# A change to a kernel

A Trainium2 kernel in raw Bass. Each change is traced through the code before it is run; then its result is given, and at the end why.

## The inputs

From the reference program:

~~~python
kernel_name = 'mk_adaln_ffn_d2_seqx_r8_7a10b1'
~~~

The reference program's inputs, by name, type and shape:

~~~text
x: float32 [128, 32, 128]
cond_8: float32 [128, 8]
L0_cond_W_base: float32 [128, 128]
L0_cond_b_base: float32 [128]
L0_cond_As: float32 [8, 16, 128]
L0_cond_Bs: float32 [8, 128, 16]
L0_ffn_weight: float32 [128, 128]
L0_ffn_gamma: float32 [128]
L0_ffn_beta: float32 [128]
L1_cond_skill_gate: float32 [8, 128, 512]
L1_cond_skill_up: float32 [8, 128, 512]
L1_cond_skill_down: float32 [8, 512, 128]
L1_cond_shared_gate: float32 [128, 512]
L1_cond_shared_up: float32 [128, 512]
L1_cond_shared_down: float32 [512, 128]
L1_ffn_w_gate: float32 [384, 128]
L1_ffn_w_up: float32 [384, 128]
L1_ffn_w_down: float32 [128, 384]
~~~

## The kernel

This version passes the check below. Parts that the changes do not touch are left out, as marked.

~~~python
from contextlib import ExitStack
import concourse.bass as bass
from concourse import mybir
F32 = mybir.dt.float32
F32R = mybir.dt.float32r
BF16 = mybir.dt.bfloat16
I32 = mybir.dt.int32
I16 = mybir.dt.int16
U16 = mybir.dt.uint16
U32 = mybir.dt.uint32
ALU = mybir.AluOpType
ACT = mybir.ActivationFunctionType
X = mybir.AxisListType.X
ADD, SUB, MUL = ALU.add, ALU.subtract, ALU.mult
RMAX = bass.bass_isa.ReduceOp.max
T = 32
E = 8
NT = 70
NSLOT = 288
CH = 18
RM = 12582912.0
EARLY = 3
class Queue:
    def __init__(self, sem):
        self.sem, self.n, self.items = sem, 0, []
    def do(self, fn, *waits, sig=True):
        self.n += bool(sig)
        self.items.append((waits, fn, self.sem if sig else None, 1))
        return (self.sem, self.n)
    def dma(self, fn, sem, count, *waits):
        self.items.append((waits, fn, sem, 16))
        return (sem, 16 * count)
    def wait(self, *waits):
        self.items.append((waits, None, None, 0))
    def emit(self, eng):
        seen = {}
        for waits, fn, sem, by in self.items:
            for s, v in waits:
                if v > seen.get(s.name, 0):
                    eng.wait_ge(s, v)
                    seen[s.name] = v
            if fn is not None:
                ins = fn(eng)
                if sem is not None:
                    ins.then_inc(sem, by)
def program(nc, x, cond, Wb, bb, As, Bs, fw, gamma, beta, sg, su, sd, hg, hu, hd, wg, wu, wd, out):
    ctx = ExitStack()
    with ctx:
        base = 16512
        off = [base]
        def at(name, shape, dt, o=None):
            n = 2 if dt in (BF16, I16, U16) else 4
            for d in shape[1:]:
                n *= d
            n = (n + 31) // 32 * 32
            if o is None:
                o = off[0]
                off[0] += n
            assert o + n <= 229344, (name, o + n)
            return nc.alloc_sbuf_tensor_at(name, shape, dt, offset=o)
        def sem(name):
            return ctx.enter_context(nc.semaphore(name))
        ps = ctx.enter_context(nc.psum_tensor("ps", [128, 4096], F32))
        bank = [ps[:, 512 * i:512 * i + 512] for i in range(8)]
        X1h = at("X1h", [128, T, 128], F32R)
        X1l = at("X1l", [128, T, 128], F32R)
        identF = at("identF", [128, 128], F32)
        identR = at("identR", [128, 128], F32R)
        WQ = at("WQ", [128, 9, 128], F32)
        Pm = at("Pm", [128, NSLOT], F32R)
        S = at("S", [128, 192], F32)
# ... lines 72 to 77 left out
        WD = at("WD", [128, 2, E * 512], F32R)
        RB = off[0]
        xin = at("xin", [128, T, 128], F32)
        xnT = at("xnT", [128, T * 128], F32)
        xTh = at("xTh", [128, 3, 512], F32R)
        xTl = at("xTl", [128, 3, 512], F32R)
        hs = at("hs", [128, 2, 512], F32)
        sq = at("sq", [128, 2, 512], F32)
        wbr = at("wbr", [128, 128], F32)
        asr = at("asr", [128, 128], F32)
        bsr = at("bsr", [128, 128], F32)
        w2r = at("w2r", [128, 128], F32)
        fwr = at("fwr", [128, 128], F32)
        tneg = at("tneg", [128, 128], F32)
        tpos = at("tpos", [128, 128], F32)
        tsc = at("tsc", [128, 128], F32)
        ones = at("ones", [128, 128], F32)
        tri = at("tri", [128, 128], F32)
        ctr = at("ctr", [128, 128], F32)
        iof = at("iof", [128, NSLOT], F32)
        tmpP = at("tmpP", [128, NSLOT], F32)
        ioi = at("ioi", [128, NSLOT], I32, RB + 30720)
        etF = at("etF", [1, 72], F32)
        ST = at("ST", [128, 2, 8], F32)
        KC = at("KC", [128, 8], F32)
        stg = at("stg", [128, 4, 512], F32)
        WbTh = at("WbTh", [128, 128], F32R)
        WbTl = at("WbTl", [128, 128], F32R)
        AsTh = at("AsTh", [128, 128], F32R)
        AsTl = at("AsTl", [128, 128], F32R)
        BT = at("BT", [128, 128], F32)
        w2T = at("w2T", [128, 128], F32)
# ... lines 110 to 112 left out
        XW = CH * 128
# ... lines 114 to 123 left out
        SD = at("SD", [128, 2, 512], F32R, o + 67584)
        C = at("C", [128, T, 128], F32, R1)
# ... lines 126 to 132 left out
        U = at("U", [128, 3, 4096], F32, R1 + 49152)
        G = at("G", [128, 3, 4096], F32, RB)
# ... lines 135 to 143 left out
        UF = at("UF", [128, 6, 1024], F32, R1 + 73728)
# ... lines 145 to 147 left out
        yscr = nc.dram_tensor("yscr", (4 * NT, 4096), F32, kind="Internal").ap()
        pe, act, dve, pool, sp = (Queue(sem(n)) for n in ("s_pe", "s_act", "s_dve", "s_pool", "s_sp"))
        def tr(o_, i_, id_):
            return lambda e: e.transpose(o_, i_, id_)
        def mm(o_, l, r, start, stop):
            return lambda e: e.matmul(o_, l, r, start=start, stop=stop, skip_group_check=True)
        def cp(o_, i_):
            return lambda e: e.tensor_copy(o_, i_)
        def acp(o_, i_, func=ACT.Copy, **kw):
            return lambda e: e.activation(o_, i_, func, **kw)
        def tt(o_, a, b, op):
            return lambda e: e.tensor_tensor(o_, a, b, op)
        def ts(o_, a, s1, s2, op0, op1=ALU.bypass):
            return lambda e: e.tensor_scalar(o_, a, s1, s2, op0, op1)
        def stt(o_, a, s, b, op0, op1):
            return lambda e: e.scalar_tensor_tensor(out=o_, in0=a, scalar=s, in1=b, op0=op0, op1=op1)
        def red(o_, i_, op, absv=False):
            return lambda e: e.tensor_reduce(o_, i_, X, op, apply_absolute_value=absv)
        def split(src, hi, lo, *waits, free=()):
            a = act.do(acp(hi, src), *waits, *free)
            return a, dve.do(tt(lo, src, hi.bitcast(F32), SUB), a, *waits, *free)
        s_in = [sem(f"s_in{i}") for i in range(8)]
        s_stg = [sem(f"s_stg{i}") for i in range(4)]
        l_x, l_stg, stg_free = [], {}, {}
        def load_w(n):
            e_, m, b = n // 3, n % 3, n % 4
            src = (sg, su, sd)[m][e_]
            dst = stg[:, b, :]
            if m == 2:
                src, dst = src.rearrange("(c p) h -> p c h", p=128), dst.rearrange("p (c h) -> p c h", c=4)
            l_stg[n] = sp.dma(lambda e: e.dma_start(dst, src), s_stg[b], n // 4 + 1, *opt(stg_free, n - 4))
        def opt(d, k):
            return (d[k],) if k in d else ()
        l_cond = act.dma(lambda e: e.dma_start(S[:, 0:8], cond), s_in[0], 1)
        act.dma(lambda e: e.dma_start(asr[:, :], As.rearrange("e r c -> (e r) c")), s_in[1], 1)
        act.dma(lambda e: e.dma_start(bsr[:, :].rearrange("o (e r) -> o e r", e=E), Bs.rearrange("e o r -> o e r")), s_in[1], 2)
        l_w0 = act.dma(lambda e: e.dma_start(wbr[:, :], Wb), s_in[1], 3)
        def load_x(j):
            k = sem(f"s_x{j}")
            l_x.append(sp.dma(lambda e, j=j: e.dma_start(xin[:, 8 * j:8 * j + 8, :], x[:, 8 * j:8 * j + 8, :]), k, 1))
        load_x(0)
        load_w(0)
        load_w(1)
        load_x(1)
        sp.dma(lambda e: e.dma_start(fwr[:, :], fw), s_in[2], 1)
        sp.dma(lambda e: e.dma_start(S[:, 143:144], bb.rearrange("(n a) -> n a", a=1)), s_in[2], 2)
        load_x(2)
        sp.dma(lambda e: e.dma_start(S[:, 8:9], gamma.rearrange("(n a) -> n a", a=1)), s_in[2], 3)
        l_fw = sp.dma(lambda e: e.dma_start(S[:, 9:10], beta.rearrange("(n a) -> n a", a=1)), s_in[2], 4)
        load_x(3)
        load_w(2)
        load_w(3)
        pool.do(lambda e: e.memset(identF[:, :], 0.0))
        pool.do(lambda e: e.memset(ones[:, :], 1.0))
        k_io8 = pool.do(lambda e: e.iota(ioi[:, :], pattern=[[1, NSLOT]], base=0, channel_multiplier=0))
        k0 = pool.do(lambda e: e.memset(tri[:, :], 1.0))
        k_id = pool.do(lambda e: e.affine_select(out=identF[:, :], in_=identF[:, :], compare_op=ALU.not_equal, fill=1.0,
                                                 base=0, pattern=[[-1, 128]], channel_multiplier=1), k0)
        k_tri = pool.do(lambda e: e.affine_select(out=tri[:, :], in_=tri[:, :], compare_op=ALU.is_gt, fill=0.0,
                                                  base=0, pattern=[[1, 128]], channel_multiplier=-1), k0)
        k_ctr = pool.do(ts(ctr[:, :], identF[:, :], 1.0, -1.0 / 128, MUL, ADD), k_id)
        k_kc = pool.do(lambda e: e.memset(KC[:, 0:4], -0.5))
        k_kd = pool.do(lambda e: e.memset(KC[:, 4:5], 1.0 / 128))
        nw = 0
        def split_w(count):
            nonlocal nw
            for n in range(nw, min(nw + count, 3 * E)):
                e_, m, b = n // 3, n % 3, n % 4
                ws = slice(512 * e_, 512 * e_ + 512)
                hi, lo = ((WMh[m][:, ws], WMl[m][:, ws]) if m < 2 else (WD[:, 0, ws], WD[:, 1, ws]))
                a = act.do(acp(hi, stg[:, b, :]), l_stg[n])
                stg_free[n] = pool.do(tt(lo, stg[:, b, :], hi.bitcast(F32), SUB), a)
                if n + 4 < 3 * E:
                    load_w(n + 4)
                nw = n + 1
        tok = {}
        def route():
            b = dve.do(lambda e: e.tensor_reduce(S[:, 12:13], S[:, 0:8], X, ALU.max, negate=True), l_cond)
            c_e = act.do(acp(S[:, 16:24], S[:, 0:8], ACT.Exp, bias=S[:, 12:13], scale=1.0, accum_out=S[:, 13:14]), b)
            a = dve.do(ts(w2r[:, :].rearrange("b (e r) -> b e r", e=E),
                          S[:, 0:8].rearrange("b (e a) -> b e a", a=1).broadcast_to([128, E, 16]), 2.0, None, MUL), l_cond)
            p_ = pe.do(tr(bank[6][:, 384:512], w2r[:, :], identF[:, :]), a, k_id)
            tok["w2"] = dve.do(cp(w2T[:, :], bank[6][:, 384:512]), p_)
            d_ = dve.do(lambda e: e.reciprocal(S[:, 14:15], S[:, 13:14]), c_e)
            dve.do(cp(identR[:, :], identF[:, :]), k_id)
            tok["idR"] = (dve.sem, dve.n)
            d_ = dve.do(ts(S[:, 16:24], S[:, 16:24], S[:, 14:15], None, MUL), d_)
            a = dve.do(cp(iof[:, :], ioi[:, :]), k_io8)
            d_ = dve.do(lambda e: e.max(S[:, 24:32], S[:, 16:24]), d_)
            yield
            d_i = dve.do(lambda e: e.max_index(sidx[:, :], S[:, 24:32], S[:, 16:24]), d_)
            d_ = dve.do(tt(S[:, 32:33], S[:, 24:25], S[:, 25:26], ADD), d_)
            dve.do(cp(S[:, 40:42], sidx[:, 0:2]), d_i)
            d_ = dve.do(lambda e: e.reciprocal(S[:, 33:34], S[:, 32:33]), d_)
            d2 = (dve.sem, dve.n - 1)
            dve.do(ts(S[:, 48:56], iof[:, 0:8], S[:, 40:41], None, ALU.is_equal), d2)
            d_ = dve.do(ts(S[:, 34:36], S[:, 24:26], S[:, 33:34], None, MUL), d_)
            d3 = dve.do(ts(S[:, 56:64], iof[:, 0:8], S[:, 41:42], None, ALU.is_equal), d2)
            d_ = dve.do(ts(S[:, 36:38], S[:, 34:36], 1.0 - 1.0 / 12, None, MUL), d_)
            d4 = dve.do(tt(S[:, 64:72], S[:, 48:56], S[:, 56:64], ADD), d3)
            tok["w01"] = dve.do(stt(S[:, 38:40], S[:, 34:36], 1.0 / 12, S[:, 36:38], MUL, ADD), d_)
            pe.do(mm(bank[6][:, 0:8], tri[:, :], S[:, 64:72], True, True), d4, k_tri, sig=False)
            p_ = pe.do(mm(bank[6][:, 8:16], ones[:, :], S[:, 64:72], True, True))
            yield
            dve.do(cp(S[:, 72:80], bank[6][:, 0:8]), p_)
            d_ = dve.do(ts(S[:, 80:88], bank[6][:, 8:16], 0.25, 0.375, MUL, ADD), p_)
            yield
            d_ = dve.do(ts(S[:, 80:88], S[:, 80:88], RM, RM, ADD, SUB), d_)
            yield
            d_ = dve.do(cp(S[:, 88:96], S[:, 80:88]), d_)
            yield
            for i in range(1, E):
                d_ = dve.do(tt(S[:, 88 + i:89 + i], S[:, 87 + i:88 + i], S[:, 88 + i:89 + i], ADD), d_)
                yield
            d_ = dve.do(tt(S[:, 96:104], S[:, 88:96], S[:, 80:88], SUB), d_)
            d5 = dve.do(ts(etF[:, :], iof[0:1, 0:72], S[0:1, 88:89], None, ALU.is_ge))
            yield
            d_ = dve.do(stt(S[:, 96:104], S[:, 96:104], 4.0, S[:, 72:80], MUL, ADD), d_)
            for i in range(1, E - 1):
                yield
                d5 = dve.do(stt(etF[:, :], iof[0:1, 0:72], S[0:1, 88 + i:89 + i], etF[:, :], ALU.is_ge, ADD), d5)
                if i < 3:
                    k = 48 if i == 1 else 56
                    d_ = dve.do(tt(S[:, k:k + 8], S[:, k:k + 8], S[:, 96:104], MUL), d_)
                if i == 3:
                    d_ = dve.do(red(S[:, 42:44].rearrange("p (k a) -> p k a", a=1),
                                    S[:, 48:64].rearrange("p (k e) -> p k e", k=2), ADD), d_)
                if i == 4:
                    tok["sidx"] = dve.do(cp(sidx[:, 0:2], S[:, 42:44]), d_)
            yield
            dve.do(ts(tmpP[:, :], iof[:, :], S[:, 42:43], None, ALU.is_equal), d_)
            tok["et"] = dve.do(ts(etI[:, :], etF[:, :], 512.0, None, MUL), d5)
            yield
            tok["P"] = dve.do(stt(Pm[:, :], iof[:, :], S[:, 43:44], tmpP[:, :], ALU.is_equal, ADD), (dve.sem, dve.n))
            yield
            d_ = dve.do(red(S[:, 10:11], fwr[:, :], ADD, True), l_fw)
            yield
            p_ = pe.do(mm(bank[6][:, 16:17], ones[:, :], S[:, 10:11], True, True), d_)
            d_ = dve.do(ts(S[:, 44:45], bank[6][:, 16:17], 0.7 / 16384, None, MUL), p_)
            yield
            d6 = dve.do(ts(S[:, 45:46], S[:, 44:45], -1.0, None, MUL), d_)
            dve.do(ts(tpos[:, :], fwr[:, :], S[:, 44:45], None, ALU.is_gt), d_)
            yield
            d_ = dve.do(ts(tneg[:, :], fwr[:, :], S[:, 45:46], None, ALU.is_lt), d6)
            yield
            d7 = dve.do(tt(tsc[:, :], tpos[:, :], tneg[:, :], ADD), d_)
            d_ = dve.do(tt(tpos[:, :], tpos[:, :], tneg[:, :], SUB), d_)
            yield
            d7 = dve.do(red(S[:, 46:47], tsc[:, :], ADD), d7)
            yield
            d_ = dve.do(tt(tsc[:, :], tpos[:, :], fwr[:, :], MUL), d7)
            yield
            d_ = dve.do(red(S[:, 47:48], tsc[:, :], ADD), d_)
            yield
            pe.do(mm(bank[6][:, 18:20], ones[:, :], S[:, 46:48], True, True), d_, sig=False)
            p_ = pe.do(tr(bank[6][:, 128:256], tpos[:, :], identF[:, :]))
            d_ = dve.do(ts(S[:, 140:141], bank[6][:, 18:19], 1.0, None, ALU.max), p_)
            tok["tern"] = dve.do(cp(tern[:, :], bank[6][:, 128:256]), p_)
            yield
            d_ = dve.do(lambda e: e.reciprocal(S[:, 141:142], S[:, 140:141]), d_)
            yield
            tok["alpha"] = dve.do(tt(S[:, 142:143], S[:, 141:142], bank[6][:, 19:20], MUL), d_)
        routing = route()
        def fill(k=1):
            for _ in range(k):
                next(routing, None)
        d_rm = dve.do(lambda e: e.memset(S4[:, 36:37], RM))
        RMC = S4[:, 36:37]
        fill(1)
        pe.do(mm(bank[7][:, 0:128], wbr[:, :], ctr[:, :], True, True), l_w0, k_ctr, sig=False)
        pe.do(mm(bank[7][:, 256:384], bsr[:, :], ctr[:, :], True, True), sig=False)
        pe.do(mm(bank[7][:, 384:385], ctr[:, :], S[:, 143:144], True, True), l_fw, sig=False)
        p_ = pe.do(tr(bank[7][:, 128:256], asr[:, :], identF[:, :]), k_id)
        a_ws = {}
        for i, h_ in ((1, AsTh), (0, WbTh)):
            a_ws[i] = act.do(acp(h_[:, :], bank[7][:, 128 * i:128 * i + 128]), p_)
        a_bt = act.do(acp(BT[:, :], bank[7][:, 256:384]), p_)
        a_bc = act.do(acp(KC[:, 5:6], bank[7][:, 384:385]), p_)
        for i, h_, l_ in ((1, AsTh, AsTl), (0, WbTh, WbTl)):
            d_ws = dve.do(tt(l_[:, :], bank[7][:, 128 * i:128 * i + 128], h_[:, :].bitcast(F32), SUB), a_bc)
        d_gb = dve.do(tt(KC[:, 6:7], KC[:, 5:6], S[:, 8:9], MUL), a_bc, l_fw)
        A0, A1, AZ, AV, AR = (bank[0], bank[1]), bank[2], bank[3], bank[4], (bank[5], bank[7])
        a_xh, d_xl, d_hs, p_h, p_z, p_v, p_r = {}, {}, {}, {}, {}, {}, {}
        a_sq, a_zg, d_v, k_rs, d_xn, a_be, d_red = {}, {}, {}, {}, {}, {}, {}
        def cols(j):
            return slice(512 * j, 512 * j + 512)
        FILLS = (9, 7, 5, 4, 4, 4, 4, 4, 4, 4, 4)
        SPLITS = (1, 2, 2, 2, 3, 3, 3, 3, 2, 2, 1)
        for n in range(12):
            i = n
            if i < 8:
                for t in range(4):
                    p_ = pe.do(tr(A0[i % 2][:, 128 * t:128 * t + 128], xin[:, 4 * i + t, :], identF[:, :]),
                               l_x[i // 2], k_id, *opt(d_xl, i - 2), sig=(t == 3))
                a_xh[i] = act.do(acp(xTh[:, i % 3, :], A0[i % 2]), p_, *opt(p_z, i - 3))
                d_xl[i] = dve.do(tt(xTl[:, i % 3, :], A0[i % 2], xTh[:, i % 3, :].bitcast(F32), SUB), a_xh[i], *opt(p_z, i - 3))
            i = n - 4
            if 0 <= i < 8:
                a_be[i] = act.do(acp(xnT[:, cols(i)], xnT[:, cols(i)], ACT.Identity, bias=S[:, 9:10]), d_xn[i])
            i = n - 2
            if 0 <= i < 8:
                b = i % 3
                pe.do(mm(AZ, WbTh[:, :], xTh[:, b, :], True, False), a_ws[0], *opt(a_zg, i - 1), sig=False)
                pe.do(mm(AZ, WbTl[:, :], xTh[:, b, :], False, False), d_ws, sig=False)
                pe.do(mm(AZ, WbTh[:, :], xTl[:, b, :], False, False), sig=False)
                p_z[i] = pe.do(mm(AZ, BT[:, :], hs[:, i % 2, :], False, True), a_bt, d_hs[i])
                a_sq[i] = act.do(acp(sq[:, i % 2, :], AZ, ACT.Square, bias=KC[:, 5:6]), p_z[i], *opt(p_v, i - 2))
                a_zg[i] = act.do(acp(xnT[:, cols(i)], AZ, ACT.Identity, scale=S[:, 8:9], bias=KC[:, 6:7]), p_z[i], d_gb)
            fill(2)
            i = n - 1
            if 0 <= i < 8:
                b = i % 3
                pe.do(mm(A1, AsTh[:, :], xTh[:, b, :], True, False), a_xh[i], d_ws, *opt(d_hs, i - 1), sig=False)
                pe.do(mm(A1, AsTl[:, :], xTh[:, b, :], False, False), sig=False)
                p_h[i] = pe.do(mm(A1, AsTh[:, :], xTl[:, b, :], False, True), d_xl[i])
                d_hs[i] = dve.do(tt(hs[:, i % 2, :].rearrange("p (t b) -> p t b", t=4), A1.rearrange("p (t b) -> p t b", t=4),
                                    w2T[:, :].rearrange("p (a b) -> p a b", a=1).broadcast_to([128, 4, 128]), MUL),
                                 p_h[i], tok["w2"], *opt(p_z, i - 2))
            i = n - 4
            if 0 <= i < 8:
                d_red[i] = dve.do(red(S[:, 184 + i:185 + i], xnT[:, cols(i)], ALU.max, True), a_be[i])
            if n < 11:
                fill(FILLS[n] // 2)
            i = n - 2
            if 0 <= i < 8:
                for t in range(4):
                    p_v[i] = pe.do(mm(AV[:, t:t + 1], sq[:, i % 2, 128 * t:128 * t + 128], KC[:, 4:5], True, True),
                                   a_sq[i], k_kd, *opt(d_v, i - 1), sig=(t == 3))
                d_v[i] = dve.do(ts(ST[:, i % 2, 0:4], AV[:, 0:4], 1.0, 1e-5, MUL, ADD), p_v[i], *opt(k_rs, i - 2))
                k_rs[i] = pool.do(tt(ST[:, i % 2, 4:8], ST[:, i % 2, 0:4], KC[:, 0:4], ALU.pow), d_v[i], k_kc, *opt(p_r, i - 2))
            i = n - 3
            if 0 <= i < 8:
                B = AR[i % 2]
                for t in range(4):
                    p_r[i] = pe.do(mm(B[:, 128 * t:128 * t + 128], ST[:, i % 2, 4 + t:5 + t].broadcast_to([128, 128]),
                                      identF[:, :], True, True), k_rs[i], a_bc, d_ws, *opt(d_xn, i - 2), sig=(t == 3))
                d_xn[i] = dve.do(tt(xnT[:, cols(i)], B, xnT[:, cols(i)], MUL), p_r[i], a_zg[i])
            if n < 11:
                split_w(SPLITS[n])
                fill(FILLS[n] - FILLS[n] // 2)
            if n == 4:
                sp.dma(lambda e: e.dma_start(WQ[:, 0:3, :], wu.rearrange("(k p) h -> p k h", p=128)), s_in[3], 1)
                sp.dma(lambda e: e.dma_start(WQ[:, 3:6, :], wg.rearrange("(k p) h -> p k h", p=128)), s_in[3], 2)
                l_r9 = sp.dma(lambda e: e.dma_start(WQ[:, 6:9, :], wd.rearrange("p (k i) -> p k i", k=3)), s_in[3], 3)
        fill(100)
        act.do(acp(S[:, 11:12], S[:, 13:14], ACT.Gelu_apprx_tanh))
        k_wm = (pool.sem, pool.n)
        a_wm = (act.sem, act.n)
        d_w01, d_sidx, d_P, d_et, d_idR = tok["w01"], tok["sidx"], tok["P"], tok["et"], tok["idR"]
        d_ = dve.do(red(S[:, 180:181], S[:, 184:192], ALU.max), *d_red.values())
        def allmax(src, dst, d_):
            return pool.do(lambda e: e.partition_all_reduce(dst, src, 128, RMAX), d_)
        k_ = allmax(S[:, 180:181], S[:, 181:182], d_)
        d_ = dve.do(ts(S[:, 182:183], S[:, 181:182], 1e-8, 1.0 / 127, ALU.max, MUL), k_)
        dve.do(lambda e: e.reciprocal(S[:, 183:184], S[:, 182:183]), d_)
        d_sa = dve.do(tt(S[:, 180:181], S[:, 182:183], S[:, 142:143], MUL), d_)
        a_q, p_q, d_q, x_h, x_l, d_qt = {}, {}, {}, {}, {}, {}
        lastA = (pe.sem, pe.n), (act.sem, act.n)
        bx = 0
        fbx = {4: (), 5: (), 6: (), 7: ()}
        got = {("m", 0): []}
        def quant(j):
            c = slice(512 * j, 512 * j + 512)
            a_q[j] = act.do(acp(xnT[:, c], xnT[:, c], ACT.Identity, scale=S[:, 183:184], bias=RMC), d_sa, d_rm)
            d_qt[j] = dve.do(ts(qT[:, c], xnT[:, c], RM, None, SUB), a_q[j], *lastA)
        def product(j):
            c = slice(512 * j, 512 * j + 512)
            for t in range(4):
                p_ = pe.do(mm(bank[j % 4][:, 128 * t:128 * t + 128], qT[:, c][:, 128 * t:128 * t + 128], tern[:, :],
                              True, True), d_qt[j], *opt(d_q, j - 4), sig=(t == 3))
            p_q[j] = p_
        def add_x(j):
            xj = xin[:, 4 * j:4 * j + 4, :].rearrange("p t c -> p (t c)")
            xh = X1h[:, 4 * j:4 * j + 4, :].rearrange("p t c -> p (t c)")
            xl = X1l[:, 4 * j:4 * j + 4, :].rearrange("p t c -> p (t c)")
            d_q[j] = dve.do(stt(xj, bank[j % 4], S[:, 180:181], xj, MUL, ADD), p_q[j])
            x_h[j] = act.do(acp(xh, xj), d_q[j])
            x_l[j] = pool.do(tt(xl, xj, xh.bitcast(F32), SUB), x_h[j])
        def early(j, part):
            nonlocal bx
# ... lines 428 to 430 left out
            for t in range(4):
                p_ = pe.do(mm(bank[k][:, 72 * t:72 * t + 72], src[:, 4 * j + t, :], Pm[:, 0:72], True, True),
                           (x_h, x_l)[part][j], *fbx[k], *lastA, d_P, sig=(t == 3))
            o_ = xg[part][0][:, :].rearrange("p (s t) -> p t s", t=T)[:, 4 * j:4 * j + 4, :]
            i_ = bank[k][:, 0:288].rearrange("p (t s) -> p t s", s=72)
            d_ = dve.do(cp(o_, i_), p_, *lastA) if part else act.do(acp(o_, i_), p_, *lastA)
            fbx[k] = (d_,)
            got[("m", 0)].append(d_)
        reg = {}
        def expert_of(i):
            def ld(e):
                reg[i] = e.value_load(etI[0:1, i:i + 1], min_val=0, max_val=7 * 512)
            pe.items.append(((d_et,), ld, None, 0))
        expert_of(0)
        for j in range(13):
# ... lines 446 to 453 left out
            if 5 <= j:
                early(j - 5, 1)
        part1 = [(pool.sem, pool.n), (dve.sem, dve.n), (act.sem, act.n), (pe.sem, pe.n)]
        s_sh = [sem(f"s_sh{k}") for k in range(2)]
        k_s = {}
        for m in range(3):
            dst, src = stgB[:, m % 2, :], (hg, hu, hd)[m]
            if m == 2:
                dst, src = dst.rearrange("p (c h) -> p c h", c=4), src.rearrange("(c p) h -> p c h", p=128)
            l = sp.dma(lambda e, dst=dst, src=src: e.dma_start(dst, src), s_sh[m % 2], m // 2 + 1, *part1, *opt(k_s, m - 2))
            hi, lo = (SHh[m][:, :], SHl[m][:, :]) if m < 2 else (SD[:, 0, :], SD[:, 1, :])
            a = pool.do(ts(hi, stgB[:, m % 2, :], 1.0, 0.0, MUL, ADD), l, *part1)
            k_s[m] = pool.do(tt(lo, stgB[:, m % 2, :], hi.bitcast(F32), SUB), a)
        k_sh = k_s[2]
        def four_bits():
            Sb = S4[:, 0:36]
            w9 = WQ[:, :, :].rearrange("p k (q i) -> p (k q) i", i=32)
            def wide(c):
                return c.rearrange("p (q a) -> p q a", a=1).broadcast_to([128, 36, 32])
            d_ = dve.do(lambda e: e.tensor_reduce(Sb, w9, X, ALU.max, apply_absolute_value=True), l_r9)
            yield
            d_ = dve.do(ts(Sb, Sb, 1.0 / 7.0, 1e-12, MUL, ALU.max), d_)
            yield
            d_ = dve.do(lambda e: e.reciprocal(S[:, 104:140], Sb), d_)
            yield
            d_ = dve.do(tt(w9, w9, wide(S[:, 104:140]), MUL), d_)
            yield
            d_ = dve.do(ts(WQ[:, :, :], WQ[:, :, :], RM, RM, ADD, SUB), d_)
            yield
            tok["wq"] = dve.do(tt(w9, w9, wide(Sb), MUL), d_)
        BG, BU, BH, BY, BX = (bank[0], bank[1]), (bank[2], bank[3]), (bank[4], bank[5]), bank[6], bank[7]
# ... lines 485 to 491 left out
        def gather(key):
# ... lines 493 to 508 left out
            fX = (a,)
            got.setdefault(key, []).append(a)
        d_h, s_ht = {}, {}
        def gu(i):
# ... lines 513 to 518 left out
            for m, B in ((0, BG[b]), (1, BU[b])):
# ... lines 520 to 522 left out
                if m == 0:
                    a = act.do(acp(Gb[:, b, :], B, ACT.Gelu_apprx_tanh), p_, *opt(d_h, i - 2), *first)
                    fG[b] = (a,)
            d_h[i] = dve.do(tt(Hb[:, b, :], Gb[:, b, :], BU[b], MUL), p_, a, *fH[b])
# ... lines 527 to 529 left out
        def turn(i):
            b = i % 2
            for q in range(4):
                p_ = pe.do(tr(BH[b][:, 128 * q:128 * q + 128], Hb[:, b, 128 * q:128 * q + 128], identF[:, :]),
                           d_h[i], *fT[b], sig=(q == 3))
            fH[b] = (p_,)
            a = act.do(acp(HTh[:, b, :], BH[b]), p_, *fHT[b])
            s_ht[i] = dve.do(tt(HTl[:, b, :], BH[b], HTh[:, b, :].bitcast(F32), SUB), a)
            fT[b] = (s_ht[i],)
        s_y = [sem(f"s_y{k}") for k in range(4)]
        y_tok = [None] * 4
        def down(i):
# ... lines 542 to 553 left out
            d_ = dve.do(red(Yb[:, r, :].rearrange("p (n a) -> p n a", a=1),
                            BY[:, 0:256].rearrange("p (a n) -> p n a", a=2), ADD), p_, *fYb[r])
            y_tok[r] = sp.dma(lambda e, i=i, r=r: e.dma_start(
                yscr[4 * i:4 * i + 4, :].rearrange("s (t h) -> (s t) h", t=T), Yb[:, r, :]), s_y[r], i // 4 + 1, d_)
            fYb[r] = (y_tok[r],)
            fY = (d_,)
        d_hb, p_up, a_up = {}, {}, {}
        def shared_up(n):
# ... lines 562 to 565 left out
            for m, B in ((0, BG[b]), (1, BU[b])):
# ... lines 567 to 569 left out
                if m == 0:
                    a_up[n] = act.do(acp(Gb[:, b, :], B, ACT.Gelu_apprx_tanh), p_up[n], *opt(d_hb, n - 2),
                                     *opt(d_h, NT - 1), *opt(d_h, NT - 2))
                    fG[b] = (a_up[n],)
        for i in range(NT + 2):
# ... lines 575 to 588 left out
            elif i < NT:
                for j in range(4):
                    if units[("s", j)]:
                        gather(("s", j))
                        break
        moe_done = ((pe.sem, pe.n), (dve.sem, dve.n), (act.sem, act.n))
        s_g = sem("s_g")
        pool.wait(*y_tok, d_sidx, *moe_done)
        l_g = None
        for k, D in enumerate((G0, G1)):
            l_g = pool.dma(lambda e, k=k, D=D: e.indirect_dma_start(
                out=D[:, :, :].rearrange("p t c -> p (t c)"), out_offset=None, in_=yscr[:, :],
                in_offset=bass.IndirectOffsetOnAxis(ap=sidx[:, k:k + 1], axis=0)), s_g, k + 1)
# ... lines 602 to 604 left out
        def shared_hidden(n):
            d_hb[n] = dve.do(tt(HbS[:, n % 4, :], Gb[:, n % 2, :], BU[n % 2], MUL), p_up[n], a_up[n], *opt(h_lo, n - 4), *moe_done)
            fU[n % 2] = (d_hb[n],)
        def shared_split(n):
            j, q = n // 4, n % 4
            a = act.do(acp(HSh[:, j % 2, q, :], HbS[:, n % 4, :]), d_hb[n], *fHS[j % 2], *moe_done)
            h_lo[n] = (dve if n < 5 or n > 29 else pool).do(tt(HSl[:, j % 2, q, :], HbS[:, n % 4, :], HSh[:, j % 2, q, :].bitcast(F32), SUB), a)
        def flat(A, j, a=0, b=4):
            return A[:, 4 * j + a:4 * j + b, :].rearrange("p t c -> p (t c)")
        def weigh(j):
            k_g[j] = pool.do(ts(flat(G0, j), flat(G0, j), S[:, 38:39], 0.0, MUL, ADD), l_g, d_w01)
            d_k[j] = dve.do(stt(flat(G0, j), flat(G1, j), S[:, 39:40], flat(G0, j), MUL, ADD), k_g[j])
# ... lines 617 to 630 left out
        def turn_k(j):
            nonlocal fK
            for t in range(4):
                p_ = pe.do(tr(BH[1][:, 128 * t:128 * t + 128], G0[:, 4 * j + t, :], identF[:, :]), d_k[j], *fK, sig=(t == 3))
            if j < EARLY:
                d_y[j] = dve.do(tt(flat(C, j), BH[1], flat(C, j), ADD), p_, d_y[j])
                fK = (d_y[j],)
            else:
                a_k[j] = act.do(acp(flat(C, j), BH[1]), p_)
                fK = (a_k[j],)
        def largest_c(j):
            d_c.append(dve.do(red(S[:, 184 + j:185 + j], flat(C, j), ALU.max, True), d_y[j]))
        fK, a_k = moe_done, {}
        fYS = [(*fY, moe_done[1]), (*fY, moe_done[1])]
        def turn_wf(g_):
            nonlocal d_wf
            for q in range(3):
                p_ = pe.do(tr(BX[:, 128 * q:128 * q + 128], WQ[:, 3 * g_ + q, :], identF[:, :]), *fX, *opt(a_wf, g_ - 1),
                           *((d_wf,) if d_wf else ()), tok["wq"], *opt(d_hb, 15), sig=(q == 2))
            if g_ < 2:
                h_ = WFh[:, 3 * g_:3 * g_ + 3, :].rearrange("p k c -> p (k c)")
                l_ = WFl[:, 3 * g_:3 * g_ + 3, :].rearrange("p k c -> p (k c)")
            else:
                h_, l_ = WFd[:, :, 0, :], WFd[:, :, 1, :]
            src = BX[:, 0:384] if g_ < 2 else BX[:, 0:384].rearrange("p (k c) -> p k c", k=3)
            a_wf[g_], d_wf = split(src, h_, l_, p_)
        a_wf, d_wf = {}, None
        turns = {11: 0, 13: 1, 15: 2, 16: 3, 20: 4, 24: 5, 28: 6, 30: 7}
# ... lines 659 to 678 left out
        largest_c(7)
        end2 = [(pe.sem, pe.n), (act.sem, act.n), (dve.sem, dve.n), (pool.sem, pool.n)]
        act.do(acp(S[:, 11:12], S[:, 13:14], ACT.Sigmoid))
        MX, SX, IX, SU, IU, SG_, IG, SGQ, S2, I2, S3, I3, _, _, _, SXQ, SGR = range(48, 65)
        def col(k):
            return S[:, k:k + 1]
# ... lines 685 to 690 left out
        def quant_c(j):
            cs = slice(512 * j, 512 * j + 512)
            a = act.do(acp(C_i[:, cs], flat(C, j), ACT.Identity, scale=col(IX)), d_ix, *end2)
            if j % 2:
                k_ = pool.do(ts(flat(C, j), C_i[:, cs], 1.0, 0.0, MUL, ADD), a)
                a = act.do(acp(XCh[:, cs], C_i[:, cs]), a)
                d_xc[j] = pool.do(tt(XCl[:, cs], flat(C, j), XCh[:, cs].bitcast(F32), SUB), a, k_, *end2)
            else:
                a = pool.do(ts(XCh[:, cs], C_i[:, cs], 1.0, 0.0, MUL, ADD), a, *end2) if j else act.do(acp(XCh[:, cs], C_i[:, cs]), a)
                d_xc[j] = dve.do(tt(XCl[:, cs], C_i[:, cs], XCh[:, cs].bitcast(F32), SUB), a, *end2)
        bi = 0
        fb = {k: tuple(end2) for k in range(8)}
        dred = []
        def up_gate(w_, j):
# ... lines 705 to 707 left out
            for q in range(3):
                k = bi % 8
                B = bank[k]
# ... lines 711 to 715 left out
                fb[k] = (a,)
                dred.append(dve.do(red(S[:, m + q:m + q + 1], D[:, q, cs], ALU.max, True), a))
                bi += 1
        def scale_of(w_):
            k1 = 61 + w_
            d_ = dve.do(red(col(k1), S[:, 64 + 24 * w_:88 + 24 * w_], ALU.max), dred[-1])
            k_ = allmax(col(k1), col(MX), d_)
            sc, iv = (SU, IU) if w_ == 0 else (SG_, IG)
            d_ = dve.do(ts(col(sc), col(MX), col(SXQ), 1e-12, MUL, ALU.max), k_, d_sxq)
            d_ = dve.do(lambda e, iv=iv, sc=sc: e.reciprocal(col(iv), col(sc)), d_)
            return dve.do(tt(col(iv), col(iv), col(SX), MUL), d_)
# ... lines 727 to 730 left out
        for w_, j in order:
# ... lines 732 to 734 left out
            if (w_, j) == (0, 7):
                d_su = scale_of(0)
        endu = (pe.sem, pe.n)
        Uf = U[:, :, :].rearrange("p k n -> p (k n)")
        Gf = G[:, :, :].rearrange("p k n -> p (k n)")
        edge = (0, 256, 768, *range(1536, 11777, 1024), 12288)
        NP = len(edge) - 1
        def pc(p):
            return slice(edge[p], edge[p + 1])
        def part(A, k, p):
            return A[:, k, 0:edge[p + 1] - edge[p]]
        ON_POOL = (2, 4, 6, 8, 10)
        PIECES = (0, 1, 3, 2, 5, 4, 7, 6, 9, 8, 11, 10, 12, 13)
        THEN = {0: (0,), 1: (1,), 3: (3,), 5: (5, 2), 7: (7, 4), 9: (9, 6), 11: (11, 8), 12: (12,), 13: (10, 13)}
        k_f = {}
        k_u = {}
        def whole_u(p):
            k_u[p] = pool.do(ts(U_i[:, pc(p)], Uf[:, pc(p)], col(IU), 0.0, MUL, ADD), d_su, *opt(k_u, p - 1))
        for p in range(7):
            whole_u(p)
# ... lines 755 to 758 left out
        for n in range(NP + 1):
# ... lines 760 to 762 left out
            if 0 <= p < NP:
                a_s[p] = act.do(acp(part(tS, p % 4, p), G_i[:, pc(p)], ACT.Sigmoid, scale=col(SG_)), a_g[p], endu, *opt(k_t, p - 4))
                k_t[p] = pool.do(ts(part(t_i, p % 4, p), part(tS, p % 4, p), 65536.0, 0.0, MUL, ADD), a_s[p], *opt(d_y2, p - 4))
                d_y2[p] = dve.do(tt(Gf[:, pc(p)], G_i[:, pc(p)], part(t_i, p % 4, p), MUL), k_t[p], a_g[p])
                k = p + 5
# ... lines 768 to 794 left out
        def whole(j):
            xh = X1h[:, 4 * j:4 * j + 4, :].rearrange("p t c -> p (t c)").bitcast(F32)
            xl = X1l[:, 4 * j:4 * j + 4, :].rearrange("p t c -> p (t c)").bitcast(F32)
            k_x[j] = pool.do(tt(ob[:, j % 4, :], xh, xl, ADD), *opt(l_o, j - 4), endu)
        whole(0)
        whole(1)
# ... lines 801 to 803 left out
        d_s = dve.do(tt(col(I3), col(I3), col(62), MUL), d_)
        s_ob = [sem(f"s_ob{k}") for k in range(4)]
        o_, d_o = {}, {}
        def quant_o(j):
            cs = slice(512 * j, 512 * j + 512)
            for q in (slice(0, 1), slice(1, 2), slice(2, 3)) if j < 1 else (slice(0, 3),):
                a = act.do(acp(O_i[:, q, cs], G[:, q, cs], ACT.Identity, scale=col(I3)), d_s)
                if j % 2:
                    a = pool.do(ts(Oh[:, q, cs], O_i[:, q, cs], 1.0, 0.0, MUL, ADD), a)
                else:
                    a = act.do(acp(Oh[:, q, cs], O_i[:, q, cs]), a)
                o_[j] = dve.do(tt(Ol[:, q, cs], O_i[:, q, cs], Oh[:, q, cs].bitcast(F32), SUB), a)
        p_o = {}
        def down_o(j):
            for t in range(4):
                c1 = slice(512 * j + 128 * t, 512 * j + 128 * t + 128)
                z = ps[:, 1024 * (j % 4) + 256 * t:1024 * (j % 4) + 256 * t + 256]
                for q in range(3):
                    pe.do(mm(z.rearrange("p (a n) -> p a n", a=2), Oh[:, q, c1], WFd[:, q, :, :], q == 0, False),
                          o_[j], *opt(d_o, j - 4), sig=False)
                    p_o[j, t] = pe.do(mm(z[:, 0:128], Ol[:, q, c1], WFd[:, q, 0, :], False, q == 2), sig=(q == 2 and t % 2))
        def add_o(j):
            r = j % 4
            if j >= 2:
                whole(j)
            for t in (0, 2) if j == 7 else (0,):
                w = 2 if j == 7 else 4
                zz = ps[:, 1024 * r + 256 * t:1024 * r + 256 * (t + w)].rearrange("p (t a n) -> p a t n", a=2, n=128)
                o3 = ob[:, r, 128 * t:128 * (t + w)].rearrange("p (t n) -> p t n", n=128)
                d_ = dve.do(stt(o3, zz[:, 0], col(S3), o3, MUL, ADD), p_o[j, t + w - 1], k_x[j])
                d_o[j] = dve.do(stt(o3, zz[:, 1], col(S3), o3, MUL, ADD), d_)
                l_o[j] = sp.dma(lambda e, t=t, w=w, o3=o3: e.dma_start(out[:, 4 * j + t:4 * j + t + w, :], o3),
                                s_ob[r], j // 4 + 1 + (t > 0), d_o[j])
        for n in range(10):
# ... lines 838 to 841 left out
            if n >= 2:
                add_o(n - 2)
        sp.wait(*(l_o[j] for j in range(4, 8)))
        block = ctx.enter_context(nc.Block())
        @block.sync
        def _(e):
            sp.emit(e)
        @block.gpsimd
        def _(e):
            pool.emit(e)
        @block.scalar
        def _(e):
            act.emit(e)
        @block.vector
        def _(e):
            dve.emit(e)
        @block.tensor
        def _(e):
            pe.emit(e)
_INS = ['x', 'cond_8', 'L0_cond_W_base', 'L0_cond_b_base', 'L0_cond_As', 'L0_cond_Bs', 'L0_ffn_weight', 'L0_ffn_gamma',
        'L0_ffn_beta', 'L1_cond_skill_gate', 'L1_cond_skill_up', 'L1_cond_skill_down', 'L1_cond_shared_gate',
        'L1_cond_shared_up', 'L1_cond_shared_down', 'L1_ffn_w_gate', 'L1_ffn_w_up', 'L1_ffn_w_down']
def kernel(**inputs):
# ... lines 865 to 870 left out
    for name in _INS:
        a = _np.ascontiguousarray(inputs[name])
        arrays[f"in_{name}_dram"] = a
        args.append(nc.dram_tensor(f"in_{name}_dram", a.shape, _mybir.dt.from_np(a.dtype), kind="ExternalInput").ap())
    args.append(nc.dram_tensor("out_0_dram", (128, 32, 128), _mybir.dt.float32, kind="ExternalOutput").ap())
# ... lines 876 to 879 left out
~~~

## The check

Each version is built for the chip and then run in the instruction-level simulator with its race detector on. The run must end, and the outputs must be finite and agree with the reference within bounds. A version can fail by a data race, a semaphore race, a deadlock, NaN or inf, wrong values, a read of memory that it has not written, or a refusal by the build. The simulator fills memory that was never written with NaN and refuses most reads of bytes that still belong to an earlier tile. The race detector takes semaphore waits and drains, with what follows from them, as order. Queue order serves between TensorE's matmuls and transposes, except in the row-tile case below; on another engine it does not order a compute instruction's write after an earlier compute instruction's read, whatever the distance. It also counts as data races, when nothing orders them, two engines on one PSUM bank and 32-partition quadrant, reads included; two matmuls from different row tiles of one tiling mode into one bank and quadrant; and two Pool instructions in which different Q7 cores both read or both write the same 16 partitions, the cores being counted from each operand's start partition. A wait on an engine's compute instruction covers its earlier compute instructions. Most reads of SBUF or PSUM bytes last written under another tensor's name are refused, padding included.

## Change 1, to the kernel above

~~~diff
--- before.py
+++ after.py
@@ -180,21 +180,18 @@
             return (d[k],) if k in d else ()
         l_cond = act.dma(lambda e: e.dma_start(S[:, 0:8], cond), s_in[0], 1)
         act.dma(lambda e: e.dma_start(asr[:, :], As.rearrange("e r c -> (e r) c")), s_in[1], 1)
-        act.dma(lambda e: e.dma_start(bsr[:, :].rearrange("o (e r) -> o e r", e=E), Bs.rearrange("e o r -> o e r")), s_in[1], 2)
-        l_w0 = act.dma(lambda e: e.dma_start(wbr[:, :], Wb), s_in[1], 3)
-        def load_x(j):
-            k = sem(f"s_x{j}")
-            l_x.append(sp.dma(lambda e, j=j: e.dma_start(xin[:, 8 * j:8 * j + 8, :], x[:, 8 * j:8 * j + 8, :]), k, 1))
-        load_x(0)
+        l_a0 = act.dma(lambda e: e.dma_start(wbr[:, :], Wb), s_in[1], 2)
+        act.dma(lambda e: e.dma_start(bsr[:, :].rearrange("o (e r) -> o e r", e=E), Bs.rearrange("e o r -> o e r")), s_in[4], 1)
+        l_w0 = act.dma(lambda e: e.dma_start(S[:, 143:144], bb.rearrange("(n a) -> n a", a=1)), s_in[4], 2)
+        act.dma(lambda e: e.dma_start(S[:, 8:9], gamma.rearrange("(n a) -> n a", a=1)), s_in[4], 3)
+        l_gb = act.dma(lambda e: e.dma_start(S[:, 9:10], beta.rearrange("(n a) -> n a", a=1)), s_in[4], 4)
+        for a_, b_ in ((0, 4), (4, 8), (8, 16), (16, 24), (24, 32)):
+            k = sem(f"s_x{a_}")
+            l = sp.dma(lambda e, a_=a_, b_=b_: e.dma_start(xin[:, a_:b_, :], x[:, a_:b_, :]), k, 1)
+            l_x += [l] * ((b_ - a_) // 4)
         load_w(0)
         load_w(1)
-        load_x(1)
-        sp.dma(lambda e: e.dma_start(fwr[:, :], fw), s_in[2], 1)
-        sp.dma(lambda e: e.dma_start(S[:, 143:144], bb.rearrange("(n a) -> n a", a=1)), s_in[2], 2)
-        load_x(2)
-        sp.dma(lambda e: e.dma_start(S[:, 8:9], gamma.rearrange("(n a) -> n a", a=1)), s_in[2], 3)
-        l_fw = sp.dma(lambda e: e.dma_start(S[:, 9:10], beta.rearrange("(n a) -> n a", a=1)), s_in[2], 4)
-        load_x(3)
+        l_fw = sp.dma(lambda e: e.dma_start(fwr[:, :], fw), s_in[2], 1)
         load_w(2)
         load_w(3)
         pool.do(lambda e: e.memset(identF[:, :], 0.0))
@@ -246,6 +243,7 @@
             d_ = dve.do(ts(S[:, 36:38], S[:, 34:36], 1.0 - 1.0 / 12, None, MUL), d_)
             d4 = dve.do(tt(S[:, 64:72], S[:, 48:56], S[:, 56:64], ADD), d3)
             tok["w01"] = dve.do(stt(S[:, 38:40], S[:, 34:36], 1.0 / 12, S[:, 36:38], MUL, ADD), d_)
+            yield
             pe.do(mm(bank[6][:, 0:8], tri[:, :], S[:, 64:72], True, True), d4, k_tri, sig=False)
             p_ = pe.do(mm(bank[6][:, 8:16], ones[:, :], S[:, 64:72], True, True))
             yield
@@ -282,6 +280,7 @@
             yield
             d_ = dve.do(red(S[:, 10:11], fwr[:, :], ADD, True), l_fw)
             yield
+            yield
             p_ = pe.do(mm(bank[6][:, 16:17], ones[:, :], S[:, 10:11], True, True), d_)
             d_ = dve.do(ts(S[:, 44:45], bank[6][:, 16:17], 0.7 / 16384, None, MUL), p_)
             yield
@@ -298,6 +297,7 @@
             d_ = dve.do(tt(tsc[:, :], tpos[:, :], fwr[:, :], MUL), d7)
             yield
             d_ = dve.do(red(S[:, 47:48], tsc[:, :], ADD), d_)
+            yield
             yield
             pe.do(mm(bank[6][:, 18:20], ones[:, :], S[:, 46:48], True, True), d_, sig=False)
             p_ = pe.do(tr(bank[6][:, 128:256], tpos[:, :], identF[:, :]))
@@ -314,33 +314,35 @@
         d_rm = dve.do(lambda e: e.memset(S4[:, 36:37], RM))
         RMC = S4[:, 36:37]
         fill(1)
-        pe.do(mm(bank[7][:, 0:128], wbr[:, :], ctr[:, :], True, True), l_w0, k_ctr, sig=False)
-        pe.do(mm(bank[7][:, 256:384], bsr[:, :], ctr[:, :], True, True), sig=False)
-        pe.do(mm(bank[7][:, 384:385], ctr[:, :], S[:, 143:144], True, True), l_fw, sig=False)
-        p_ = pe.do(tr(bank[7][:, 128:256], asr[:, :], identF[:, :]), k_id)
-        a_ws = {}
-        for i, h_ in ((1, AsTh), (0, WbTh)):
-            a_ws[i] = act.do(acp(h_[:, :], bank[7][:, 128 * i:128 * i + 128]), p_)
-        a_bt = act.do(acp(BT[:, :], bank[7][:, 256:384]), p_)
-        a_bc = act.do(acp(KC[:, 5:6], bank[7][:, 384:385]), p_)
-        for i, h_, l_ in ((1, AsTh, AsTl), (0, WbTh, WbTl)):
-            d_ws = dve.do(tt(l_[:, :], bank[7][:, 128 * i:128 * i + 128], h_[:, :].bitcast(F32), SUB), a_bc)
-        d_gb = dve.do(tt(KC[:, 6:7], KC[:, 5:6], S[:, 8:9], MUL), a_bc, l_fw)
         A0, A1, AZ, AV, AR = (bank[0], bank[1]), bank[2], bank[3], bank[4], (bank[5], bank[7])
         a_xh, d_xl, d_hs, p_h, p_z, p_v, p_r = {}, {}, {}, {}, {}, {}, {}
         a_sq, a_zg, d_v, k_rs, d_xn, a_be, d_red = {}, {}, {}, {}, {}, {}, {}
+        a_ws, d_ws = {}, {}
         def cols(j):
             return slice(512 * j, 512 * j + 512)
-        FILLS = (9, 7, 5, 4, 4, 4, 4, 4, 4, 4, 4)
-        SPLITS = (1, 2, 2, 2, 3, 3, 3, 3, 2, 2, 1)
+        FILLS = (3, 3, 4, 4, 5, 5, 5, 5, 5, 5, 5)
+        SPLITS = (0, 1, 2, 3, 3, 3, 3, 3, 3, 2, 1)
         for n in range(12):
             i = n
             if i < 8:
                 for t in range(4):
                     p_ = pe.do(tr(A0[i % 2][:, 128 * t:128 * t + 128], xin[:, 4 * i + t, :], identF[:, :]),
-                               l_x[i // 2], k_id, *opt(d_xl, i - 2), sig=(t == 3))
+                               l_x[i], k_id, *opt(d_xl, i - 2), sig=(t == 3))
                 a_xh[i] = act.do(acp(xTh[:, i % 3, :], A0[i % 2]), p_, *opt(p_z, i - 3))
                 d_xl[i] = dve.do(tt(xTl[:, i % 3, :], A0[i % 2], xTh[:, i % 3, :].bitcast(F32), SUB), a_xh[i], *opt(p_z, i - 3))
+            if n == 0:
+                p_ = pe.do(tr(bank[7][:, 128:256], asr[:, :], identF[:, :]), l_a0)
+                a_ws[1] = act.do(acp(AsTh[:, :], bank[7][:, 128:256]), p_)
+                d_ws[1] = dve.do(tt(AsTl[:, :], bank[7][:, 128:256], AsTh[:, :].bitcast(F32), SUB), a_ws[1])
+            if n == 1:
+                p_ = pe.do(mm(bank[7][:, 0:128], wbr[:, :], ctr[:, :], True, True), k_ctr, d_ws[1])
+                a_ws[0] = act.do(acp(WbTh[:, :], bank[7][:, 0:128]), p_)
+                d_ws[0] = dve.do(tt(WbTl[:, :], bank[7][:, 0:128], WbTh[:, :].bitcast(F32), SUB), a_ws[0])
+                pe.do(mm(bank[7][:, 256:384], bsr[:, :], ctr[:, :], True, True), l_w0, d_ws[0], sig=False)
+                p_ = pe.do(mm(bank[7][:, 384:385], ctr[:, :], S[:, 143:144], True, True))
+                a_bt = act.do(acp(BT[:, :], bank[7][:, 256:384]), p_)
+                a_bc = act.do(acp(KC[:, 5:6], bank[7][:, 384:385]), p_)
+                d_gb = dve.do(tt(KC[:, 6:7], KC[:, 5:6], S[:, 8:9], MUL), a_bc, l_gb)
             i = n - 4
             if 0 <= i < 8:
                 a_be[i] = act.do(acp(xnT[:, cols(i)], xnT[:, cols(i)], ACT.Identity, bias=S[:, 9:10]), d_xn[i])
@@ -348,7 +350,7 @@
             if 0 <= i < 8:
                 b = i % 3
                 pe.do(mm(AZ, WbTh[:, :], xTh[:, b, :], True, False), a_ws[0], *opt(a_zg, i - 1), sig=False)
-                pe.do(mm(AZ, WbTl[:, :], xTh[:, b, :], False, False), d_ws, sig=False)
+                pe.do(mm(AZ, WbTl[:, :], xTh[:, b, :], False, False), d_ws[0], sig=False)
                 pe.do(mm(AZ, WbTh[:, :], xTl[:, b, :], False, False), sig=False)
                 p_z[i] = pe.do(mm(AZ, BT[:, :], hs[:, i % 2, :], False, True), a_bt, d_hs[i])
                 a_sq[i] = act.do(acp(sq[:, i % 2, :], AZ, ACT.Square, bias=KC[:, 5:6]), p_z[i], *opt(p_v, i - 2))
@@ -357,7 +359,7 @@
             i = n - 1
             if 0 <= i < 8:
                 b = i % 3
-                pe.do(mm(A1, AsTh[:, :], xTh[:, b, :], True, False), a_xh[i], d_ws, *opt(d_hs, i - 1), sig=False)
+                pe.do(mm(A1, AsTh[:, :], xTh[:, b, :], True, False), a_xh[i], d_ws[1], *opt(d_hs, i - 1), sig=False)
                 pe.do(mm(A1, AsTl[:, :], xTh[:, b, :], False, False), sig=False)
                 p_h[i] = pe.do(mm(A1, AsTh[:, :], xTl[:, b, :], False, True), d_xl[i])
                 d_hs[i] = dve.do(tt(hs[:, i % 2, :].rearrange("p (t b) -> p t b", t=4), A1.rearrange("p (t b) -> p t b", t=4),
@@ -380,7 +382,7 @@
                 B = AR[i % 2]
                 for t in range(4):
                     p_r[i] = pe.do(mm(B[:, 128 * t:128 * t + 128], ST[:, i % 2, 4 + t:5 + t].broadcast_to([128, 128]),
-                                      identF[:, :], True, True), k_rs[i], a_bc, d_ws, *opt(d_xn, i - 2), sig=(t == 3))
+                                      identF[:, :], True, True), k_rs[i], a_bc, d_gb, *opt(d_xn, i - 2), sig=(t == 3))
                 d_xn[i] = dve.do(tt(xnT[:, cols(i)], B, xnT[:, cols(i)], MUL), p_r[i], a_zg[i])
             if n < 11:
                 split_w(SPLITS[n])
~~~

### Trace

1. The hunks in order.
 - Input loads: the activation queue now issues `wbr` on `s_in[1]` (second DMA), then `bsr`, `S[:,143:144]`, `S[:,8:9]`, `S[:,9:10]` on `s_in[4]` (counts 1 to 4). `x` comes in five pieces on five semaphores. `fwr` is alone on `s_in[2]`.
 - `route`: three `yield`s are added, around matmuls into bank 6.
 - Preamble on bank 7 removed. `d_ws` becomes a dictionary. `FILLS` and `SPLITS` change.
 - Loop: `l_x[i]` replaces `l_x[i // 2]`. At n=0 a bank 7 transpose of `asr` is added, at n=1 the `wbr`, `bsr` and `S[:,143]` matmuls with their copies.
 - Waits: `d_ws[0]` before `WbTl`, `d_ws[1]` before `AsTh`, `d_gb` before the bank 5/7 broadcasts.

2. Semaphore `s_in[1]`. `dma` adds 16 per transfer and returns `16 * count`. `asr` and `wbr` are the two transfers, total 32. `l_a0` is (s_in[1], 32), so its wait needs every increment of both. Both buffers have landed once it passes. Its user is `pe.do(tr(bank[7][:, 128:256], asr...), l_a0)`. The later matmul on `wbr` carries no DMA wait of its own, but sits behind this one on the PE queue. This one is sound.

3. Semaphore `s_in[4]`. The increments are `bsr` +16, `S[:,143]` +16, `S[:,8]` +16 and `S[:,9]` +16, total 64. `l_w0` is (s_in[4], 32) and `l_gb` is (s_in[4], 64).
 Do all four fly together? The items on `act` are plain `act.dma(...)` with no waits, so `emit` puts no `wait_ge` between them. All four are issued back to back.
 Can the value 32 be reached without `bsr` and `bb` having landed? The Trainium skill's DMA page says that completion is not FIFO per issuing engine, and that two DMAs in flight on one semaphore let the later one's early engine completions fill the count. HWDGE also has the issuing sequencer write the remaining 16 − k at once. `S[:,8:9]` and `S[:,9:10]` can supply part of 32 while `bsr` is still open.
 The wait `pe.do(mm(bank[7][:, 256:384], bsr..., ctr...), l_w0, d_ws[0])` can thus be met by different increments. No other PE wait on `s_in[4]` stands before it.

4. Does anything else order those increments? `d_ws[0]` depends on `k_ctr`, `d_ws[1]` and `a_ws[0]`. These lead back to `l_a0` and pool work only. The activation copies follow the DMA issues in queue order, but issue is not completion. Nothing holds the gamma and beta loads until PE has passed 32. Nothing proves that `bsr` and `S[:,143]` have landed either. The ambiguity is certain in structure, whatever the timing, and the unordered reads of `bsr` and `S[:,143:144]` follow from it.

5. For comparison, the old waits: `s_in[1]` was waited at 48 of 48 and `s_in[2]` at 64 of 64, `s_in[3]` gives 48 of 48. Each was the full total. The staging semaphores see a new load only after `stg_free[n]`, which follows the wait on `l_stg[n]`. The 32-of-64 wait is thus a new kind here.

6. Gamma and beta readers. `d_gb` waits `l_gb`, the full 64. `a_zg` reads `S[:,8:9]` behind `d_gb`. `a_be` reads `S[:,9:10]` behind `d_xn`, which goes back to `p_r`, and that waits `d_gb`. Closed.

7. Bank 7. At n=0 PE writes 128:256. ACT reads after `p_`, then DVE reads after `a_ws[1]`. At n=1 PE writes 0:128 after `d_ws[1]`; ACT, then DVE after `a_ws[0]`. PE writes 256:385 after `d_ws[0]`. ACT reads twice after `p_`. The DVE `d_gb` op touches only SBUF. The next PE writer of bank 7 is i=1 at n=4, behind `a_bc`. No two engines meet there.

8. `x` pieces. Lengths 4, 4, 8, 8, 8 give `l_x` entries 1, 1, 2, 2, 2, eight in all. Chunk i=0 uses tiles 0:4 with piece 0, i=3 tiles 12:16 with piece 8:16, i=7 tiles 28:32 with the last. Matching. `identF` at n=0 for `asr` is covered by `k_id` on the preceding PE transposes.

9. `SPLITS`: 0+1+2+3·6+2+1 = 24 = 3·E. At n=0 the range is empty and `nw` stays 0. Every weight is split before the loop ends.

10. `route`. The first `fill(1)` still sets `tok["w2"]` before `d_hs[0]` at n=1. Added yields leave `d4`, `d_` and `p_` as generator locals, so waits keep their values. Bank 6 reads and writes stay chained. `fill(100)` exhausts it. `ioi` overlaps `xnT` columns from 3584, but its reader `iof` is in the first fill and that area is written only for i=7. `fwr` readers wait `l_fw`, 16 of 16.

11. Ordering of AsT and WbT use: at n=1, `AsTh` and `AsTl` are read behind `d_ws[1]`. At n=2, `WbTh` waits `a_ws[0]`, `WbTl` waits `d_ws[0]`, and `BT` waits `a_bt`. No cycle appears, since every token is made before its user is appended.

12. Weighing. The only fault found is the PE wait for 32 on `s_in[4]` while four unwaited DMAs raise it to 64. It is met early in the run, on every schedule as a missing order of increments. The data race on `bsr` and `S[:,143]` is its consequence and might be reported instead. The values might even be right in a given timing. The forecast is a semaphore race.

Verdict before the run: it fails with a semaphore race (chance of passing: 5 in 100).

### Result

The version failed with a semaphore race.

~~~text
SemaphoreRace: PE (I-3047) waits for semaphore $109 s_in4 >= 32, which can be met by Activation (I-702) (incremented it to 16), Activation (I-703) (incremented it to 32) and also by Activation (I-704) (incremented it to 48), Activation (I-705) (incremented it to 64): on hardware the wait may pass after either.
~~~

## Trying a fix

Step 3 found it: PE I-3047 is the `bsr` matmul waiting `l_w0`, `s_in4 >= 32`; Activation I-702 and I-703 are `bsr` and `bb`, I-704 and I-705 gamma and beta. A separate semaphore for the last two makes 32 a full total without delaying that matmul.

~~~diff
--- before.py
+++ after.py
@@ -184,6 +184,7 @@
         act.dma(lambda e: e.dma_start(bsr[:, :].rearrange("o (e r) -> o e r", e=E), Bs.rearrange("e o r -> o e r")), s_in[4], 1)
         l_w0 = act.dma(lambda e: e.dma_start(S[:, 143:144], bb.rearrange("(n a) -> n a", a=1)), s_in[4], 2)
-        act.dma(lambda e: e.dma_start(S[:, 8:9], gamma.rearrange("(n a) -> n a", a=1)), s_in[4], 3)
-        l_gb = act.dma(lambda e: e.dma_start(S[:, 9:10], beta.rearrange("(n a) -> n a", a=1)), s_in[4], 4)
+        s_gb = sem("s_gb")
+        act.dma(lambda e: e.dma_start(S[:, 8:9], gamma.rearrange("(n a) -> n a", a=1)), s_gb, 1)
+        l_gb = act.dma(lambda e: e.dma_start(S[:, 9:10], beta.rearrange("(n a) -> n a", a=1)), s_gb, 2)
         for a_, b_ in ((0, 4), (4, 8), (8, 16), (16, 24), (24, 32)):
             k = sem(f"s_x{a_}")
~~~

`l_w0` now asks 32 of 32 on `s_in[4]` and `l_gb` 32 of 32 on `s_gb`, so neither wait has a substitute increment. `d_gb` still guards gamma, and beta through `p_r`. `a_sq[0]` reads `KC[:, 5:6]` behind `d_hs[0]`, which follows `d_gb` and so `a_bc`. The risks are one more semaphore and a later fault that this early stop hid; both look small. Chance of passing: 88 in 100.

The patched version passed the check.

The pass confirms that the mixed total on `s_in[4]` was the fault and that no second one lay behind it in the simulator; the patched version was not run on a chip. The patch cures the fault, since each wait now needs its semaphore's whole total. It costs one semaphore and gives up no overlap. Making the `bsr` matmul wait `l_gb` would also do, but would hold PE for gamma and beta.

## Why change 1 failed

For a wait for at least a count, an increment it did not count but that can help fill the count in place of a counted one is safe only when ordered after the wait or after the increments it counted. The gamma and beta increments were ordered after neither. The Trainium skill's DMA page asks for one semaphore per in-flight slot.

Before the change, `l_w0` was 48 of 48 on `s_in[1]`, and `l_fw`, covering `bb`, 64 of 64 on `s_in[2]`.

A chip can be harmed: the page records stale reads from two DMAs sharing a semaphore. For this kernel that is not run.

The trace in hindsight. The forecast before the run was right. Step 3 decided it, and step 5's contrast with full totals holds.

Step 4 is false in "These lead back to `l_a0` and pool work only": the PE matmul behind `a_ws[0]` also follows transposes that wait `l_x[0]` and `l_x[1]`, and `d_ws[1]` follows vector work that waits `l_cond`. None of these orders the `s_in[4]` increments, so the finding stands.

Step 12 left open which fault would be reported; the run reported the semaphore race. The patched version passed with no data race on `bsr` or `S[:, 143:144]`, so the missing order there went with it.

To carry over. When DMA loads are regrouped onto shared semaphores, add up every increment that can be in flight on each one and compare it with each wait. A wait below that sum is safe when the increments it does not count are ordered after the wait, or after the increments that it counts. Otherwise give the later DMAs a semaphore of their own, or raise the wait to the full sum.
